# A change to a kernel

A Trainium2 kernel in Tile for eight cores. Each change is traced through the code before it is run; then its result is given, and at the end why.

## The inputs

From the reference program:

~~~python
kernel_name = 'mk_adaln_ffn_d2_seqx_r4_01d0be'
~~~

The reference program's inputs, by name, type and shape, before any split over the cores:

~~~text
x: bfloat16 [16, 256, 256]
cond_1024: bfloat16 [16, 256]
L0_cond_W: bfloat16 [256, 512]
L0_cond_b: bfloat16 [256]
L0_cond_alpha: bfloat16 [256]
L0_ffn_gate_w: bfloat16 [256, 8]
L0_ffn_gate_b: bfloat16 [8]
L0_ffn_w1: bfloat16 [8, 256, 1024]
L0_ffn_b1: bfloat16 [8, 1024]
L0_ffn_w2: bfloat16 [8, 1024, 256]
L0_ffn_b2: bfloat16 [8, 256]
L1_cond_router_w: bfloat16 [8, 256]
L1_cond_router_t_w: bfloat16 [8, 256]
L1_cond_router_bias: bfloat16 [8]
L1_cond_sw1: bfloat16 [512, 256]
L1_cond_sw3: bfloat16 [512, 256]
L1_cond_sw2: bfloat16 [256, 512]
L1_cond_rw1: bfloat16 [8, 128, 256]
L1_cond_rw2: bfloat16 [8, 256, 128]
L1_ffn_w1: bfloat16 [1024, 256]
L1_ffn_b1: bfloat16 [1024]
L1_ffn_w2: bfloat16 [256, 1024]
L1_ffn_b2: bfloat16 [256]
~~~

## The kernel

This version passes the check below. Parts that the changes do not touch are left out, as marked.

~~~python
import concourse.bass as bass
import concourse.tile as tile
from concourse import mybir
from concourse.masks import make_identity
from concourse.libnrt import PhysicalAddress, get_dma_mask_from_physical, logical_to_physical_core_id
BF = mybir.dt.bfloat16
F16 = mybir.dt.float16
F32 = mybir.dt.float32
U32 = mybir.dt.uint32
A = mybir.AluOpType
AF = mybir.ActivationFunctionType
AX = mybir.AxisListType
ET = mybir.EngineType
GROUP = [list(range(8))]
MAGIC = 12582912.0
D = 256
T = 256
NEWTON = 5
def input_shard_spec():
    s = ("core_a", "core_b", "hbm")
    return {"x": (s, None, None), "cond_1024": (s, None)}
def kernel(tc, ins, outs):
    nc = tc.nc
    with tc.sbuf_pool(name="const", bufs=1) as cp:
        K(tc, ins, outs[0], cp).run()
class K:
    def __init__(self, tc, ins, out, cp):
        self.tc, self.nc, self.ins, self.out = tc, tc.nc, ins, out
        self.cp = cp
        nc = tc.nc
        self.V, self.S, self.G, self.PE = nc.vector, nc.scalar, nc.gpsimd, nc.tensor
    def bank(self, shape, dt=F32, name="pt"):
        return self.ps.tile(shape, dt, name=name, tag="b", bufs=self.nb)
    def c(self, shape, dt, name):
        return self.cp.tile(shape, dt, name=name)
    def t(self, shape, dt, name):
        return self.tp.tile(shape, dt, name=name)
    def tc_tile(self, shape, dt, name):
        return self.tp.tile(shape, dt, name=name, bufs=1)
    def run(self):
        with self.tc.sbuf_pool(name="mw", bufs=1) as self.mw:
            self.load()
            self.nb = 2
            with self.tc.psum_pool(name="psh", bufs=1, reuse_waits="tile") as self.ps:
                self.head()
            with self.tc.psum_pool(name="psr", bufs=1, reuse_waits="tile") as self.prt:
                self.route_tiles()
                with self.tc.psum_pool(name="ps0", bufs=1, reuse_waits="tile") as self.ps, self.tc.sbuf_pool(name="rnnp", bufs=1) as self.tp:
                    self.rnn()
                self.nb = 6
                with self.tc.sbuf_pool(name="fall", bufs=1, reuse_waits="tile") as self.tp, self.tc.psum_pool(name="psf", bufs=1, reuse_waits="tile") as self.ps:
                    self.route0()
            with self.tc.sbuf_pool(name="moep", bufs=2, reuse_waits="tile") as self.tp, self.tc.psum_pool(name="ps1", bufs=1, reuse_waits="tile") as self.ps:
                with self.tc.manual_schedule(engines={ET.PE, ET.Activation, ET.DVE, ET.Pool}):
                    self.moe()
        with self.tc.sbuf_pool(name="late", bufs=1, reuse_waits="tile") as self.cp, self.tc.sbuf_pool(name="latet", bufs=3, reuse_waits="tile") as self.tp:
            self.land = self.c([128, 4, 8, D], BF, "land")
            self.pid = self.nc.partition_id()
            self.nb = 4
            with self.tc.psum_pool(name="ps2", bufs=1, reuse_waits="tile") as self.ps:
                with self.tc.manual_schedule(engines={ET.PE, ET.Activation, ET.DVE}):
                    self.cond1()
                    self.quant_x()
                    self.ffn1()
                self.store()
    def load(self):
# ... lines 67 to 82 stand in the diff
        for nm, n in [("L1_ffn_b1", 8), ("L1_ffn_b2", 2), ("L0_ffn_b1", 64), ("L0_ffn_b2", 16)]:
            nc.gpsimd.dma_start(self.vec[r0:r0 + n, :], flat(nm))
            r0 += n
        self.gw = c([128, 2, 8], BF, "gw")
        sy.dma_start(self.gw[:], ins["L0_ffn_gate_w"][:, :].rearrange("(k p) e -> p k e", p=128))
        self.gb_bc = c([128, 8], BF, "gb_bc")
        sy.dma_start(self.gb_bc[:], ins["L0_ffn_gate_b"][None, :].to_broadcast([128, 8]))
        self.w1s = mw([128, 8, 2, 1024], "w1s")
        self.w2s = mw([128, 8, 8, D], "w2s")
        self.f1 = mw([128, 8, D], "f1")
        self.f2 = mw([128, 2, 1024], "f2")
        for e in range(8):
            if e == 2:
                sy.dma_start(self.f1[:], ins["L1_ffn_w1"][:, :].rearrange("(o p) i -> p o i", p=128))
                sy.dma_start(self.f2[:], ins["L1_ffn_w2"][:, :].rearrange("(o p) i -> p o i", p=128))
            sy.dma_start(self.w1s[:, e], ins["L0_ffn_w1"][e].rearrange("(k p) f -> p k f", p=128))
            sy.dma_start(self.w2s[:, e], ins["L0_ffn_w2"][e].rearrange("(k p) f -> p k f", p=128))
        self.s13T = c([128, 2, 8, 128], BF, "s13T")
        self.s2T = c([128, 4, 2, 128], BF, "s2T")
        self.r1T = c([128, 2, 8, 128], BF, "r1T")
# ... lines 103 to 106 left out
        sy.dma_start(self.rb_bc[:], ins["L1_cond_router_bias"][None, :].to_broadcast([128, 8]))
        self.fb2_bc = c([128, D], BF, "fb2_bc")
        sy.dma_start(self.fb2_bc[:], ins["L1_ffn_b2"][None, :].to_broadcast([128, D]))
        self.rw_tok = c([8, 2, D], BF, "rw_tok")
        sy.dma_start(self.rw_tok[:, 0, :], ins["L1_cond_router_w"][:, :])
        sy.dma_start(self.rw_tok[:, 1, :], ins["L1_cond_router_t_w"][:, :])
        m2 = lambda ap: ap.rearrange("p k a b -> p k (a b)")
        sy.dma_start_transpose(m2(self.s13T[:, :, 0:4]), ins["L1_cond_sw1"][:, :])
        sy.dma_start_transpose(m2(self.s13T[:, :, 4:8]), ins["L1_cond_sw3"][:, :])
        sy.dma_start_transpose(m2(self.r1T[:]), ins["L1_cond_rw1"][:, :, :].flatten_outer_dims())
        sy.dma_start_transpose(m2(self.s2T[:]), ins["L1_cond_sw2"][:, :])
        sy.dma_start_transpose(self.r2T[:].rearrange("p a b c -> p (a b c)").unsqueeze(1), ins["L1_cond_rw2"][:, :, :].flatten_outer_dims())
    def head(self):
        c, V, S, G, PE, ident = self.c, self.V, self.S, self.G, self.PE, self.ident
        self.vecT = c([128, 98], F32, "vecT")
        act0 = c([128, 1], F32, "act0")
        V.memset(act0[:], 0.0)
        self.S.activation(act0[:], act0[:], AF.Sigmoid)
        self.wz = wz = c([128, 512], BF, "wz")
        V.memset(wz[:], 0.0)
# ... lines 127 to 135 stand in the diff
        self.nleak = c([128, 2], F32, "nleak")
        self.kleak = c([128, 4], F32, "kleak")
        self.nalpha = c([128, 2], F32, "nalpha")
        V.tensor_scalar(self.leak[:], vecT[:, 2:4], -1.0, 1.0, op0=A.mult, op1=A.add)
        V.tensor_scalar(self.kleak[:, 0:2], self.leak[:], 0.9, None, op0=A.mult)
        V.tensor_scalar(self.kleak[:, 2:4], self.leak[:], -0.9, None, op0=A.mult)
        V.tensor_scalar(self.nleak[:], vecT[:, 2:4], 1.0, -1.0, op0=A.mult, op1=A.add)
        V.tensor_scalar(self.nalpha[:], vecT[:, 2:4], -1.0, None, op0=A.mult)
        self.condb = c([128, 2, 2], BF, "condb")
        V.tensor_copy(self.condb[:].rearrange("p s c -> p (s c)"), vecT[:, 4:8])
        self.c16 = c([128, 2, 2], F16, "c16")
        V.tensor_scalar(self.c16[:].rearrange("p s c -> p (s c)"), vecT[:, 4:8], 6e4, -6e4, op0=A.min, op1=A.max)
        self.lc = c([128, 2, 2], F16, "lc")
        V.tensor_tensor(self.lc[:], self.c16[:], self.leak[:].unsqueeze(1).to_broadcast([128, 2, 2]), A.mult)
        self.xc = c([128, 2, 512], F16, "xc")
        for s in range(2):
            V.tensor_scalar(self.xc[:, :, s * T:(s + 1) * T], self.xT[:, :, s * T:(s + 1) * T], 6e4, -6e4, op0=A.min, op1=A.max)
        self.ident16 = c([128, 128], F16, "ident16")
        V.tensor_copy(self.ident16[:], ident[:])
        self.nid16 = c([128, 128], F16, "nid16")
        V.tensor_scalar(self.nid16[:], ident[:], -1.0, None, op0=A.mult)
        self.dal = c([128, 2, 128], F16, "dal")
        self.dle = c([128, 2, 128], F16, "dle")
        for k in range(2):
            G.tensor_scalar(self.dle[:, k, :], ident[:], self.leak[:, k:k + 1], 0.0, op0=A.mult, op1=A.add)
        for k in range(2):
            G.tensor_scalar(self.dal[:, k, :], ident[:], self.nalpha[:, k:k + 1], 0.0, op0=A.mult, op1=A.add)
        self.Wh16 = c([128, 2, D], F16, "Wh16")
        G.tensor_copy(self.Wh16[:], self.WT[:, 0:2, :])
    def late_consts(self):
        c, V, G, PE, ident = self.c, self.V, self.G, self.PE, self.ident
# ... lines 167 to 171 left out
        G.tensor_copy(self.sel8[:], ident[:8, :8].unsqueeze(2).to_broadcast([8, 8, 128]))
# ... lines 173 to 179 left out
        G.tensor_copy(self.sel16[:], ident[:8, :8].unsqueeze(2).to_broadcast([8, 8, 128]))
        self.iota512 = c([128, 512], F16, "iota512")
        G.iota(self.iota512[:], pattern=[[1, 512]], base=1, channel_multiplier=0, allow_small_or_imprecise_dtypes=True)
        self.iotap = c([128, 8], F32, "iotap")
        G.iota(self.iotap[:], pattern=[[128, 8]], base=1, channel_multiplier=1, allow_small_or_imprecise_dtypes=True)
        self.ones_r = c([1, 128], F32, "ones_r")
        G.memset(self.ones_r[:], 1.0)
        self.identf = c([128, 128], F32, "identf")
        G.tensor_copy(self.identf[:], ident[:])
    def gates(self, s, pg, P):
        PE = self.PE
# ... lines 191 to 197 left out
    def rnn(self):
        V, S, G, PE, t = self.V, self.S, self.G, self.PE, self.t
# ... lines 200 to 204 left out
        prs = [self.ps.tile([128, T], F32, name=f"pr{k}", tag=f"pr{k}", bufs=1) for k in range(2)]
        for s in range(2):
            z = {n: t([128, 2, T], F16, f"{n}{s}") for n in "gufqdmJ"}
            z["H"] = t([128, 2, 258], F16, f"H{s}")
            z["x"] = self.xc[:, :, s * T:(s + 1) * T]
            z["HT"] = self.HT[:, :, s * T:(s + 1) * T]
            z["pg"] = [self.ps.tile([128, 2, T], F32, name=f"pg{s}{k}", tag=f"pg{s}{k}", bufs=1) for k in range(2)]
            z["pr"] = prs
            V.tensor_copy(z["H"][:, :, 1:2], self.c16[:, s, :].unsqueeze(2))
            un.append(z)
        K2 = range(2)
        def xpart(s, it):
            z = un[s]
            for k in K2:
                for j in K2:
                    PE.matmul(z["pg"][k][:, 0, :], self.WT[:, 2 + j, k * 128:(k + 1) * 128], self.xT[:, j, s * T:(s + 1) * T], start=j == 0, stop=it == 0 and j == 1)
        def hpart(s, it):
            z = un[s]
            if it:
                for k in K2:
                    for j in K2:
                        PE.matmul(z["pg"][k][:, 0, :], self.Wh16[:, j, k * 128:(k + 1) * 128], z["H"][:, j, 1:1 + T], start=False, stop=j == 1)
        def sig(s, it, k):
            z = un[s]
            S.activation(z["g"][:, k, :], z["pg"][k][:, 0, :], AF.Sigmoid, bias=self.b0[:, k:k + 1])
        def mulu(s, it, k):
            z = un[s]
            V.tensor_tensor(z["u"][:, k, :], z["g"][:, k, :], z["x"][:, k, :], A.mult)
            if it == 0 and k == 1:
                V.tensor_tensor(z["u"][:, :, 0:1], z["u"][:, :, 0:1], self.lc[:, s, :].unsqueeze(2), A.add)
        def pre(s, it, k):
            z = un[s]
            if not it:
                return
            P = z["H"][:, k, 1:1 + T]
            if it < 3:
# ... lines 241 to 245 left out
        def tanh(s, it, k):
            z = un[s]
            dst = z["HT"] if it == LAST else z["f"]
            S.activation(dst[:, k, :], z["pg"][k][:, 1, :] if it else z["u"][:, k, :], AF.Tanh)
        def sq(s, it, k):
            z = un[s]
            if it < 3:
                S.activation(z["q"][:, k, :], z["f"][:, k, :], AF.Square)
# ... lines 254 to 260 stand in the diff
                return
            PE.matmul(z["pr"][k][:], nid16[:], z["m"][:, k, :] if it == 3 else z["H"][:, k, 2:2 + T], start=True, stop=False)
            PE.matmul(z["pr"][k][:], id16[:], (z["HT"] if it == LAST else z["f"])[:, k, :], start=False, stop=True)
        def jac(s, it, k):
            z = un[s]
            if it < 3:
                a, b = (self.kleak[:, 2 + k:3 + k], self.kleak[:, k:k + 1]) if it == 0 else (self.nleak[:, k:k + 1], self.leak[:, k:k + 1])
                (G if k else V).tensor_scalar(z["J"][:, k, :], z["q"][:, k, :], a, b, op0=A.mult, op1=A.add)
        def scan(s, it, k):
            z = un[s]
            if it == 0:
                V.tensor_tensor_scan(z["H"][:, k, 2:2 + T], z["J"][:, k, :], z["f"][:, k, :], 0.0, op0=A.mult, op1=A.add)
            elif it < 3:
                V.tensor_tensor_scan(z["d"][:, k, :], z["J"][:, k, :], z["pr"][k][:], 0.0, op0=A.mult, op1=A.add)
            else:
                V.tensor_tensor_scan(z["H"][:, k, 2:2 + T], z["J"][:, k, :], z["pr"][k][:], self.vecT[:, 4 + 2 * s + k:5 + 2 * s + k], op0=A.mult, op1=A.add)
        def add(s, it, k):
# ... lines 278 to 287 stand in the diff
                sig(*f, 0)
                sig(*f, 1)
                mulu(*f, 0)
# ... lines 291 to 322 stand in the diff
                    S.copy(self.vecT[:, 8:98], pv[:])
            f = (1, LAST)
            self.route_logits(0)
            hpart(*f)
            rpart(0, LAST, 1)
# ... lines 328 to 334 stand in the diff
            for k in K2:
# ... lines 336 to 342 stand in the diff
                rpart(*f, k)
                S.activation(un[1]["d"][:, k, :], un[1]["pr"][k][:], AF.Square, accum_out=self.res[:, 2 + k:3 + k])
    def converged(self):
        V, PE, c = self.V, self.PE, self.c
        ok = c([128, 4], F32, "okr")
        V.tensor_scalar(ok[:], self.res[:], 1e-4, None, op0=A.is_le)
        pk = self.psr[:, 448:452]
        PE.matmul(pk, self.ones[:], ok[:], start=True, stop=True)
        nok = c([128, 1], F32, "nok")
        V.tensor_reduce(nok[:], pk, AX.X, A.add)
        oki = c([128, 1], mybir.dt.int32, "oki")
        V.tensor_copy(oki[:], nok[:])
        _, v = self.nc.values_load_multi_w_load_instructions(oki[0:1, 0:1], min_val=0, max_val=512, skip_runtime_bounds_check_because="a count of 512 zeros and ones")
        return v[0]
    def slow_rnn(self):
        V, S, G, PE, t, tc = self.V, self.S, self.G, self.PE, self.tc_tile, self.tc
        H = [t([128, 2, 258], F16, f"sH{s}") for s in range(2)]
        g, u, f, q, d = (t([128, 2, T], F16, f"s{n}") for n in "gufqd")
        J = t([128, 2, T], F16, "sJ")
        for s in range(2):
            V.memset(H[s][:], 0.0)
            V.tensor_copy(H[s][:, :, 1:2], self.c16[:, s, :].unsqueeze(2))
        def sweep(s, out):
            pg = self.bank([128, 2, T], F32, "spg")
            pre = self.bank([128, 2, T], F32, "spre")
            self.gates(s, pg, H[s])
            for k in range(2):
                S.activation(g[:, k, :], pg[:, k, :], AF.Sigmoid, bias=self.b0[:, k:k + 1])
            V.tensor_tensor(u[:], g[:], self.xc[:, :, s * T:(s + 1) * T], A.mult)
            for k in range(2):
                V.scalar_tensor_tensor(pre[:, k, :], H[s][:, k, 1:1 + T], self.leak[:, k:k + 1], u[:, k, :], op0=A.mult, op1=A.add)
            S.activation(out, pre[:], AF.Tanh)
        with tc.For_i(0, T):
            for s in range(2):
                sweep(s, f[:])
                V.tensor_tensor(q[:], f[:], f[:], A.mult)
                V.tensor_tensor(u[:], f[:], H[s][:, :, 2:2 + T], A.subtract)
                for k in range(2):
                    V.tensor_scalar(J[:, k, :], q[:, k, :], self.nleak[:, k:k + 1], self.leak[:, k:k + 1], op0=A.mult, op1=A.add)
                    V.tensor_tensor_scan(d[:, k, :], J[:, k, :], u[:, k, :], 0.0, op0=A.mult, op1=A.add)
                V.tensor_tensor(H[s][:, :, 2:2 + T], H[s][:, :, 2:2 + T], d[:], A.add)
                V.tensor_scalar(H[s][:, :, 2:2 + T], H[s][:, :, 2:2 + T], 1.0, -1.0, op0=A.min, op1=A.max)
        for s in range(2):
            sweep(s, self.HT[:, :, s * T:(s + 1) * T])
    def absmax(self, i):
        V = self.V
        if i == 0:
            c = self.c
            self.sw1 = c([128, 8], F32, "sw1")
            self.sw2 = c([128, 2], F32, "sw2")
            self.am2 = c([128, 2, 4], F32, "am2")
        if i < 4:
            V.tensor_reduce(self.sw1[:, i * 2:i * 2 + 2], self.f1[:, i * 2:i * 2 + 2], AX.X, A.max, apply_absolute_value=True)
        else:
            i -= 4
            V.tensor_reduce(self.am2[:, i // 2, (i % 2) * 2:(i % 2) * 2 + 2], self.f2[:, i // 2, (i % 2) * 512:(i % 2) * 512 + 512].rearrange("p (a b) -> p a b", a=2), AX.X, A.max, apply_absolute_value=True)
    def scales(self, w):
        V, c = self.V, self.c
        if w == 0:
            self.isw = c([128, 10], F32, "isw")
            sw, isw = self.sw1, self.isw[:, 0:8]
        else:
            V.tensor_reduce(self.sw2[:], self.am2[:], AX.X, A.max)
            sw, isw = self.sw2, self.isw[:, 8:10]
        V.tensor_scalar(sw[:], sw[:], 1e-8, 1.0 / 127.0, op0=A.max, op1=A.mult)
        V.reciprocal(isw, sw[:])
    def quantise(self, i):
        G, isw = self.G, self.isw
        if i == 0:
            self.q1 = self.mw.tile([128, 8, D], BF, name="q1")
            self.q2w = self.mw.tile([128, 2, 1024], BF, name="q2w")
        q1, q2w = self.q1, self.q2w
        qt = self.t([128, 512], F32, "qt")
        if i < 4:
            for j in range(2):
                o = i * 2 + j
                G.tensor_scalar(qt[:, j * D:(j + 1) * D], self.f1[:, o, :], isw[:, o:o + 1], MAGIC, op0=A.mult, op1=A.add)
            G.tensor_scalar(q1[:, i * 2:i * 2 + 2, :].rearrange("p a b -> p (a b)"), qt[:], -MAGIC, 1.0, op0=A.add, op1=A.mult)
            if i == 3:
                self.nc.sync.dma_start_transpose(self.f1T[:].rearrange("p a b c -> p (a b) c"), q1[:].rearrange("p a b -> p (a b)"))
        else:
            o = i - 4
            sl = (slice(None), o // 2, slice((o % 2) * 512, (o % 2) * 512 + 512))
            G.tensor_scalar(qt[:], self.f2[sl], isw[:, 8 + o // 2:9 + o // 2], MAGIC, op0=A.mult, op1=A.add)
            G.tensor_scalar(q2w[sl], qt[:], -MAGIC, 1.0, op0=A.add, op1=A.mult)
            if o == 3:
                self.nc.sync.dma_start_transpose(self.f2T[:].rearrange("p a b c -> p (a b) c"), q2w[:].rearrange("p a b -> p (a b)"))
    def prep(self):
        c, S, G, PE, ident = self.c, self.S, self.G, self.PE, self.ident
# ... lines 432 to 439 left out
    def diagonals(self):
        G, c = self.G, self.c
        self.dg = c([128, 2, 2, 128], F32, "dgs")
        for j in range(2):
            for k in range(2):
                src = self.isw[:, 8 + k:9 + k] if j else self.sw2[:, k:k + 1]
# ... lines 446 to 448 left out
    def out_scales(self):
        c, S, G, PE = self.c, self.S, self.G, self.PE
        self.swb = c([128, 2, D], F32, "swb")
        pw = self.bank([128, 2, D])
        for j in range(2):
            for k in range(2):
                PE.matmul(pw[:, j, k * 128:(k + 1) * 128], self.ones[:], self.dg[:, j, k, :], start=True, stop=True)
        S.copy(self.swb[:], pw[:])
        self.b2r = c([128, D], F32, "b2r")
        G.tensor_tensor(self.b2r[:], self.swb[:, 1], self.fb2_bc[:], A.mult)
# ... lines 459 to 461 left out
    def top2(self, scores, tiles):
        V = self.V
        mx, ix, ixf, oh = tiles
# ... lines 465 to 476 left out
        self.mx = c([128, 4, 8], F32, "amx")
# ... lines 478 to 481 left out
        self.cnt = c([128, 8], F32, "cnt")
# ... lines 483 to 493 left out
    def route_half(self, s):
        V, S, PE = self.V, self.S, self.PE
# ... lines 496 to 511 left out
    def route_counts(self):
        V, PE, m = self.V, self.PE, self.m
# ... lines 514 to 518 left out
        V.tensor_copy(self.cnt[:], pc)
        PE.matmul(pr, self.upper[:], m[:], start=True, stop=False, skip_group_check=True)
        for t in range(3):
            PE.matmul(pr[:, t + 1:4, :], self.onesb[:], m[:, t, :].unsqueeze(1).to_broadcast([128, 3 - t, 8]), start=False, stop=t == 2, skip_group_check=True)
        V.scalar_tensor_tensor(self.rk1[:], pr, 1.0, m[:], op0=A.add, op1=A.mult)
    def route0(self):
        V, S, G, PE, c, nc = self.V, self.S, self.G, self.PE, self.c, self.nc
# ... lines 526 to 528 left out
        pw = self.bank([128, 512], F32, "pw")
# ... lines 530 to 538 left out
        _, self.cv = nc.values_load_multi_w_load_instructions(self.ii[0:1, 0:8], engines=[ET.PE, ET.Activation, ET.DVE], min_val=1, max_val=512, skip_runtime_bounds_check_because="clamped to the range when written")
    def slots(self):
        V = self.V
        off, pslot, pj, pos = self.slot_tiles
        V.tensor_tensor_scan(off[:], self.ones[:, 0:8], self.cnt[:], 0.0, op0=A.mult, op1=A.add)
        V.tensor_tensor(off[:], off[:], self.cnt[:], A.subtract)
        V.tensor_scalar(self.ii[:, 8:16], off[:], 0.0, 1024.0, op0=A.max, op1=A.min)
        V.tensor_tensor(pslot[:], self.rk1[:], off[:].unsqueeze(1).to_broadcast([128, 4, 8]), A.add)
        V.tensor_tensor(pj[:], self.oh[:], pslot[:].unsqueeze(1).to_broadcast([128, 2, 4, 8]), A.mult)
        V.tensor_reduce(pos[:], pj[:].rearrange("p j t e -> p (j t) e"), AX.X, A.add)
        V.tensor_copy(self.pos16[:], pos[:])
    def positions(self):
        S, PE, c = self.S, self.PE, self.c
        pp = self.bank([8, 128], F16)
        PE.transpose(pp[:], self.pos16[:], self.ident16[:])
        self.posT = c([8, 128], F16, "posT")
        S.copy(self.posT[:], pp[:])
    def positions2(self):
        S, PE, c, posT = self.S, self.PE, self.c, self.posT
        self.posbc = c([128, 2, 512], F16, "posbc")
        for j in range(2):
            pb = self.bank([128, 512])
            for t in range(4):
                PE.matmul(pb[:, t * 128:(t + 1) * 128], self.sel16[:, j * 4 + t, :], posT[:], start=True, stop=True)
            S.copy(self.posbc[:, j, :], pb[:])
    def moe(self):
        nc, V, S, G, PE, c = self.nc, self.V, self.S, self.G, self.PE, self.c
        self.x1b = c([128, 2, 512], BF, "x1b")
        yT = [self.tc_tile([128, 1536], BF, f"yT{k}") for k in range(2)]
        py = [self.ps.tile([128, 512], F32, name=f"py{k}", tag=f"y{k}", bufs=1) for k in range(2)]
# ... lines 569 to 575 stand in the diff
            eng = {"p": PE, "a": S, "v": V}[nm]
            r = eng.shape_register(e % 4)
            eng.move_shape([r], [[(1, self.cv[e])]])
            E[e][nm] = r
        def dy(e, ap, nm):
            if nm not in E[e]:
                width(e, nm)
            return ap.shape_from_register(E[e][nm])
        def onehot(e, ts):
            if ts[0] == 0:
                E[e]["OH"] = self.t([128, 4, 512], BF, "OH")
            for t in ts:
                V.tensor_scalar(dy(e, E[e]["OH"][:, t, :], "v"), dy(e, self.iota512[:], "v"), self.rk1[:, t, e:e + 1], None, op0=A.is_equal)
        def gather(e):
            xs = E[e]["xs"] = self.t([128, 2, 512], BF, "xs")
            for k in range(2):
                px = self.bank([128, 512])
# ... lines 593 to 598 left out
        def up(e, f):
# ... lines 600 to 602 left out
            ph = self.bank([128, 512])
            for k in range(2):
                PE.matmul(dy(e, ph[:], "p"), self.w1s[:, e, k, f * 128:(f + 1) * 128], dy(e, xs[:, k, :], "p"), start=k == 0, stop=k == 1)
            bcol = self.vecT[:, 18 + e * 8 + f:19 + e * 8 + f]
            if f != 4:
                S.activation(dy(e, h1[:, f, :], "a"), dy(e, ph[:], "a"), AF.Relu, bias=bcol)
            else:
                V.tensor_scalar(dy(e, h1[:, f, :], "v"), dy(e, ph[:], "v"), bcol, 0.0, op0=A.add, op1=A.max)
        def down(e, k):
            for f in range(8):
                PE.matmul(dy(e, py[k][:], "p"), self.w2s[:, e, f, k * 128:(k + 1) * 128], dy(e, E[e]["h1"][:, f, :], "p"), start=f == 0, stop=f == 7)
            bcol, dst = self.vecT[:, 82 + e * 2 + k:83 + e * 2 + k], yT[k][:, bass.ds(self.ov[e], 512)]
            if k:
# ... lines 616 to 670 stand in the diff
                for k in range(2):
                    b = h * 2 + i
                    PE.transpose(pt[:, i, k, :], yT[k][:, b * 128:(b + 1) * 128], self.ident[:])
            (S.copy if h % 2 else V.tensor_copy)(ysl[:, h * 2:h * 2 + 2], pt[:])
# ... lines 675 to 681 stand in the diff
        for t in range(4):
            for k in range(2):
                PE.matmul(pl[:, t, :], self.condbc[:, (t // 2) * 2 + k, :], self.rwT[:, 1, k, :], start=k == 0, stop=False)
            for k in range(2):
                PE.matmul(pl[:, t, :], self.x1b[:, k, t * 128:(t + 1) * 128], self.rwT[:, 0, k, :], start=False, stop=k == 1)
        sg = c([128, 4, 8], F32, "sg")
        S.activation(sg[:], pl[:], AF.Tanh, scale=0.5)
        V.tensor_scalar(sg[:], sg[:], 0.5, 0.5, op0=A.mult, op1=A.add)
        sel = c([128, 4, 8], F32, "sel")
        V.tensor_tensor(sel[:], sg[:], self.rb_bc[:].unsqueeze(1).to_broadcast([128, 4, 8]), A.add)
# ... lines 692 to 697 left out
        V.tensor_reduce(den[:], ss[:], AX.X, A.add)
# ... lines 699 to 704 left out
        V.reciprocal(rec[:], rec[:])
        V.tensor_tensor(rec[:], rec[:], ok[:], A.mult)
        bc = lambda a: a[:].unsqueeze(2).to_broadcast([128, 4, 8])
# ... lines 708 to 711 left out
    def spread(self):
        PE = self.PE
        pm = self.ps.tile([8, 512], BF, name="pm", tag="y0", bufs=1)
        for t in range(4):
            PE.transpose(pm[:, t * 128:(t + 1) * 128], self.cb[:, t, :], self.ident[:])
        cT = self.c([8, 512], BF, "cT")
        self.V.tensor_copy(cT[:], pm[:])
        self.wb = self.c([128, 8, 512], BF, "wb")
        nc = self.nc
        dr = nc.dram_tensor("cTd", [8, 512], BF)
        nc.sync.dma_start(dr[:, :], cT[:])
        for j in range(0, 8, 2):
            nc.sync.dma_start(self.wb[:, j:j + 2, :].rearrange("p a b -> p (a b)"), dr[j:j + 2, :].flatten()[None, :].to_broadcast([128, 1024]))
    def warm(self, n):
# ... lines 726 to 748 stand in the diff
        if act:
            S.activation(h[:], src, AF.Identity, scale=scale, bias=bias)
        else:
            V.tensor_scalar(h[:], src, scale, bias, op0=A.mult, op1=A.add)
        V.tensor_scalar(dst, h[:], 1024.0, 1024.0, op0=A.max, op1=A.subtract)
    def cond1(self):
        V, S, PE, c, t = self.V, self.S, self.PE, self.c, self.t
        x1b = self.x1b
        HS = c([128, 12, 512], BF, "HS")
        gl = c([128, 8, 512], BF, "gl")
        self.k1024 = c([128, 1], F32, "k1024")
# ... lines 760 to 797 stand in the diff
            for i in (10, 11):
                acc(i, k)
            V.tensor_reduce(mx2[:, k:k + 1], pys[k][:], AX.X, A.max)
        mx1 = c([128, 1], F32, "mx1")
        V.tensor_reduce(mx1[:], mx2[:], AX.X, A.max)
        self.mx1, self.pys = mx1, pys
# ... lines 804 to 817 stand in the diff
        for i in range(2):
            tt = slice((2 * h + i) * 128, (2 * h + i + 1) * 128)
            for k in range(2):
                PE.matmul(px[:, i, k * 128:(k + 1) * 128], self.xT[:, k, tt], self.ident[:], start=i == 0 and k == 0, stop=False, skip_group_check=True)
            for b in range(8):
                PE.matmul(px[:, i, :], self.OHT[:, b, tt], self.ysl[:, b].rearrange("p k d -> p (k d)"), start=False, stop=i == 1 and b == 7, skip_group_check=True)
        return lambda: V.tensor_tensor(self.x1s[:, 2 * h:2 * h + 2], px[:], self.swb[:, 1].unsqueeze(1).to_broadcast([128, 2, D]), A.mult)
    def ffn1(self):
        V, S, G, PE, c, t = self.V, self.S, self.G, self.PE, self.c, self.t
        hs = c([128, 8, 512], F32, "hs")
        h16 = c([128, 8, 512], F16, "hh")
        hb = c([128, 8, 512], BF, "hb")
# ... lines 830 to 832 left out
        G.tensor_scalar(c1[:], self.sw1[:], self.c0[:, 0:1], 1.0 / 3.0, op0=A.mult, op1=A.mult)
        G.tensor_scalar(rb1[:], self.b1s[:], self.c0[:, 1:2], 3.0, op0=A.mult, op1=A.mult)
        G.tensor_scalar(rb1[:], rb1[:], MAGIC, MAGIC, op0=A.add, op1=A.subtract)
        G.tensor_tensor(rb1[:], rb1[:], c1[:], A.mult)
        for o in range(8):
            p = self.bank([128, 512]) if o < 4 else self.ps.tile([128, 512], F32, name=f"ph{o}", tag="m", bufs=2) if o < 6 else self.ps.tile([128, 512], F32, name=f"ph{o}", tag=f"y{o - 6}", bufs=1)
            for k in range(2):
                PE.matmul(p[:], self.f1T[:, o, k, :], self.qx[:, k, :], start=k == 0, stop=k == 1)
            V.tensor_reduce(hm[:, o:o + 1], p[:], AX.X, A.max)
            S.activation(hs[:, o, :], p[:], AF.Relu, scale=c1[:, o:o + 1], bias=rb1[:, o:o + 1])
        V.tensor_tensor(hm[:], hm[:], c1[:], A.mult)
# ... lines 844 to 883 stand in the diff
    def store(self):
        nc, tc, land = self.nc, self.tc, self.land
# ... lines 886 to 906 stand in the diff
~~~

## The check

Each version is built for the chip and then run in the instruction-level simulator with its race detector on. The run must end, and the outputs must be finite and agree with the reference within bounds. A version can fail by a data race, a semaphore race, a deadlock, NaN or inf, wrong values, a read of memory that it has not written, or a refusal by the build. The simulator fills memory that was never written with NaN and refuses most reads of bytes that still belong to an earlier tile. Tile gives a tile its slot at its first write; tiles of one tag take their slots in the order in which the code first writes them, while other ready work may be reordered; a deadlock over slots is found when the kernel is built.

## Change 1, to the kernel above

~~~diff
--- before.py
+++ after.py
@@ -67,16 +67,21 @@
         nc, ins, c = self.nc, self.ins, self.c
         sy, ac = nc.sync, nc.scalar
         mw = lambda shape, name: self.mw.tile(shape, BF, name=name)
-        self.vec0 = c([8, 128], BF, "vec0")
+        self.vec0 = c([128, 8], BF, "vec0")
         self.vec = c([90, 128], BF, "vec")
         flat = lambda nm: (ins[nm][:, :].flatten() if len(ins[nm].shape) == 2 else ins[nm][:]).rearrange("(n p) -> n p", p=128)
-        ac.dma_start(self.vec0[0:2, :], flat("L0_cond_b"))
-        ac.dma_start(self.vec0[2:4, :], flat("L0_cond_alpha"))
-        ac.dma_start(self.vec0[4:8, :], flat("cond_1024"))
+        col = lambda nm: (ins[nm][:, :].flatten() if len(ins[nm].shape) == 2 else ins[nm][:]).rearrange("(n p) -> p n", p=128)
+        with nc.allow_non_contiguous_dma("a few hundred elements, one per partition"):
+            sy.dma_start(self.vec0[:, 0:2], col("L0_cond_b"))
+            ac.dma_start(self.vec0[:, 2:4], col("L0_cond_alpha"))
+            ac.dma_start(self.vec0[:, 4:8], col("cond_1024"))
         self.xT = c([128, 2, 512], BF, "xT")
-        sy.dma_start_transpose(self.xT[:], ins["x"][:, :, :].flatten_outer_dims())
         self.WT = c([128, 4, D], BF, "WT")
-        sy.dma_start_transpose(self.WT[:], ins["L0_cond_W"][:, :])
+        xf = ins["x"][:, :, :].flatten_outer_dims()
+        sy.dma_start_transpose(self.WT[:, 2:4], ins["L0_cond_W"][:, D:2 * D])
+        sy.dma_start_transpose(self.xT[:, :, 0:T], xf[0:T, :])
+        sy.dma_start_transpose(self.xT[:, :, T:2 * T], xf[T:2 * T, :])
+        sy.dma_start_transpose(self.WT[:, 0:2], ins["L0_cond_W"][:, 0:D])
         self.ident = c([128, 128], BF, "ident")
         make_identity(nc, self.ident[:])
         r0 = 0
@@ -127,9 +132,7 @@
         pw = self.bank([128, 512], F32, "pw")
         for i in range(7):
             PE.matmul(pw[:], wz[:, 0:128], wz[:], start=True, stop=True)
-        pv = self.bank([128, 8], BF)
-        PE.transpose(pv[:], self.vec0[:], ident[:8, :8])
-        V.tensor_copy(self.vecT[:, 0:8], pv[:])
+        V.tensor_copy(self.vecT[:, 0:8], self.vec0[:])
         vecT = self.vecT
         self.b0 = vecT[:, 0:2]
         self.leak = c([128, 2], F32, "leak")
@@ -254,7 +257,7 @@
         def mm(s, it):
             z = un[s]
             if it == 3:
-                V.tensor_tensor(z["m"][:], z["J"][:], z["H"][:, :, 1:1 + T], A.mult)
+                G.tensor_tensor(z["m"][:], z["J"][:], z["H"][:, :, 1:1 + T], A.mult)
         def rpart(s, it, k):
             z = un[s]
             if not it:
@@ -278,10 +281,13 @@
             z = un[s]
             if it in (1, 2):
                 V.tensor_tensor(z["H"][:, k, 2:2 + T], z["H"][:, k, 2:2 + T], z["d"][:, k, :], A.add)
-        def block(b, f):
+        def block(b, f, spare=()):
             jac(*b, 0)
             jac(*b, 1)
+            mm(*f)
             scan(*b, 0)
+            if spare:
+                self.absmax(spare[0])
             hpart(*f)
             rpart(*b, 1)
             if f[1]:
@@ -291,32 +297,37 @@
                 pre(*f, 0)
                 mulu(*f, 1)
                 pre(*f, 1)
+            else:
+                mulu(*f, 0)
+                mulu(*f, 1)
             tanh(*f, 0)
             sq(*f, 0)
             add(*b, 0)
             scan(*b, 1)
             tanh(*f, 1)
             add(*b, 1)
+            if spare:
+                self.absmax(spare[1])
             sq(*f, 1)
-            mm(*f)
             rpart(*f, 0)
             xpart(b[0], b[1] + 1)
         with self.tc.manual_schedule(engines={ET.PE, ET.Activation, ET.DVE, ET.Pool}):
             xpart(0, 0)
             xpart(1, 0)
-            for s in range(2):
-                for k in K2:
-                    sig(s, 0, k)
-                for k in K2:
-                    mulu(s, 0, k)
+            for k in K2:
+                sig(0, 0, k)
+            for k in K2:
+                mulu(0, 0, k)
             for k in K2:
                 tanh(0, 0, k)
                 sq(0, 0, k)
+            for k in K2:
+                sig(1, 0, k)
             for it in range(LAST):
-                block((0, it), (1, it))
-                block((1, it), (0, it + 1))
-                if it == 1:
+                block((0, it), (1, it), (0, 1) if it == 3 else ())
+                if it == 3:
                     self.late_consts()
+                block((1, it), (0, it + 1), (2, 3) if it == 3 else ())
                 if it == 2:
                     pv = self.prt.tile([128, 90], BF, name="pv", tag="ptk", bufs=1)
                     PE.transpose(pv[:], self.vec[:], self.ident[:90, :90])
@@ -328,7 +339,6 @@
             for k in K2:
                 sig(*f, k)
             self.route_half(0)
-            self.absmax(0)
             for k in K2:
                 mulu(*f, k)
                 pre(*f, k)
@@ -336,7 +346,7 @@
                 S.activation(un[0]["d"][:, k, :], un[0]["pr"][k][:], AF.Square, accum_out=self.res[:, k:k + 1])
             for k in K2:
                 tanh(*f, k)
-            self.absmax(1)
+            self.absmax(4)
             self.route_logits(1)
             self.route_half(1)
             for k in K2:
@@ -569,7 +579,7 @@
         OHT = self.OHT = c([128, 8, 512], BF, "OHT")
         ysl = self.ysl = c([128, 8, 2, 128], BF, "ysl")
         act1 = c([128, 1], F32, "act1")
-        S.activation(act1[:], self.cnt[:, 0:1], AF.Silu)
+        S.activation(act1[:], self.cnt[:, 0:1], AF.Gelu)
         _, self.ov = nc.values_load_multi_w_load_instructions(self.ii[0:1, 8:16], engines=[ET.Activation, ET.DVE], min_val=0, max_val=1024, skip_runtime_bounds_check_because="clamped to the range when written")
         E = [dict() for _ in range(8)]
         def width(e, nm):
@@ -616,55 +626,48 @@
                 V.tensor_scalar(dst, py[k][:], bcol, None, op0=A.add)
             else:
                 S.activation(dst, py[k][:], AF.Identity, bias=bcol)
-        def oht_pool(b):
-            G.tensor_scalar(OHT[:, b, :], self.posbc[:, 0, :], self.iotap[:, b:b + 1], 0.0, op0=A.is_equal, op1=A.add)
+        def oht(b):
             o2 = self.t([128, 512], BF, "o2")
-            G.tensor_scalar(o2[:], self.posbc[:, 1, :], self.iotap[:, b:b + 1], 0.0, op0=A.is_equal, op1=A.add)
+            V.tensor_scalar(OHT[:, b, :], self.posbc[:, 0, :], self.iotap[:, b:b + 1], None, op0=A.is_equal)
+            V.tensor_scalar(o2[:], self.posbc[:, 1, :], self.iotap[:, b:b + 1], None, op0=A.is_equal)
             G.tensor_tensor(OHT[:, b, :], OHT[:, b, :], o2[:], A.add)
-        def oht(b):
-            V.tensor_scalar(OHT[:, b, :], self.posbc[:, 0, :], self.iotap[:, b:b + 1], None, op0=A.is_equal)
-            V.scalar_tensor_tensor(OHT[:, b, :], self.posbc[:, 1, :], self.iotap[:, b:b + 1], OHT[:, b, :], op0=A.is_equal, op1=A.add)
         for k in range(2):
             PE.matmul(py[k][:], self.wz[:, 0:128], self.wz[:], start=True, stop=True)
         onehot(0, range(4))
         gather(0)
         onehot(1, range(4))
+        self.scales(0)
+        for i in range(4):
+            self.quantise(i)
         for e in range(8):
             for f in range(8):
                 up(e, f)
                 if e < 6 and f in (1, 5):
                     onehot(e + 2, (0, 1) if f == 1 else (2, 3))
-                if 1 <= e <= 6 and f == 3:
-                    self.absmax(1 + e)
                 if e == 1 and f == 4:
                     self.positions2()
-                    for b in range(5):
-                        oht_pool(b)
-                if e == 3 and f == 7:
-                    self.scales(0)
-                if e == 6 and f == 6:
-                    self.scales(1)
             if e < 7:
                 gather(e + 1)
+            else:
+                pa = [self.bank([128, 512]) for k in range(2)]
+                for k in range(2):
+                    PE.matmul(pa[k][:], self.ident[:], self.xT[:, k, :], start=True, stop=False)
             down(e, 0)
             if e == 0:
                 self.positions()
             down(e, 1)
+            if 1 <= e <= 3:
+                self.absmax(4 + e)
             if e == 3:
-                for i in range(4):
+                self.scales(1)
+                for i in range(4, 8):
                     self.quantise(i)
             if e == 5:
                 self.prep()
-            if e == 6:
-                for i in range(4, 8):
-                    self.quantise(i)
                 self.diagonals()
-            if 2 <= e < 5:
-                oht(e + 3)
-        self.warm(3)
-        pa = [self.bank([128, 512]) for k in range(2)]
-        for k in range(2):
-            PE.matmul(pa[k][:], self.ident[:], self.xT[:, k, :], start=True, stop=False)
+            for b in {2: (0,), 3: (1,), 4: (2, 3), 5: (4, 5), 6: (6, 7)}.get(e, ()):
+                oht(b)
+        self.warm(1)
         for h in range(4):
             pt = self.bank([128, 2, 2, 128], BF)
             for i in range(2):
@@ -675,7 +678,8 @@
         for k in range(2):
             for b in range(8):
                 PE.matmul(pa[k][:], ysl[:, b, k, :], OHT[:, b, :], start=False, stop=b == 7)
-            (V.tensor_copy if k else S.copy)(self.x1b[:, k, :], pa[k][:])
+            S.copy(self.x1b[:, k, 0:256 if k else 512], pa[k][:, 0:256 if k else 512])
+        V.tensor_copy(self.x1b[:, 1, 256:512], pa[1][:, 256:512])
     def route1(self):
         V, S, PE, c = self.V, self.S, self.PE, self.c
         pl = self.bank([128, 4, 8])
@@ -726,23 +730,25 @@
         pw = self.bank([128, 512])
         for i in range(n):
             self.PE.matmul(pw[:], self.wz[:, 0:128], self.wz[:], start=True, stop=True)
-    def global_max(self, mine, tag, meanwhile):
+    def step_size(self, mine, tag, floor, meanwhile):
         V, PE, c, tc = self.V, self.PE, self.c, self.tc
-        ev = c([128, 8, 1], F32, tag + "ev")
-        with tc.collective(replica_groups=GROUP, shared_outs=[ev[:]], sems=1) as cc:
-            inc = cc.remote_dma_broadcast_einops(ev[:], mine, remote_sem=cc.sems[0], repeat="R p f -> S p R f")
+        ev = c([128, 9], F32, tag + "ev")
+        self.G.memset(ev[:, 8:9], floor)
+        land = ev[:, 0:8].unsqueeze(2)
+        with tc.collective(replica_groups=GROUP, shared_outs=[land], sems=1) as cc:
+            inc = cc.remote_dma_broadcast_einops(land, mine, remote_sem=cc.sems[0], repeat="R p f -> S p R f")
             later = meanwhile()
-            cc.wait_inc(cc.sems[0], inc, acquire=[ev[:]])
+            cc.wait_inc(cc.sems[0], inc, acquire=[land])
         mx = c([128, 1], F32, tag + "mx")
-        V.tensor_reduce(mx[:], ev[:].rearrange("p r f -> p (r f)"), AX.X, A.max)
+        V.tensor_reduce(mx[:], ev[:], AX.X, A.max)
         dg = c([128, 128], F32, tag + "dg")
-        V.tensor_scalar(dg[:], self.identf[:], mx[:], None, op0=A.mult)
+        V.tensor_scalar(dg[:], self.identf[:], mx[:], 1.0 / 255.0, op0=A.mult, op1=A.mult)
         p = self.ps.tile([128, 128], F32, name=tag + "p", tag="m", bufs=2)
         PE.matmul(p[:], self.ones[:], dg[:], start=True, stop=True)
-        later()
-        g = c([128, 1], F32, tag + "g")
-        V.tensor_reduce(g[:], p[:], AX.X, A.max)
-        return g
+        g = c([128, 2], F32, tag + "g")
+        V.tensor_reduce(g[:, 0:1], p[:], AX.X, A.max)
+        V.reciprocal(g[:, 1:2], g[:, 0:1])
+        return g, later
     def rounded(self, dst, src, scale, bias, act, n):
         V, S = self.V, self.S
         h = self.t([128, 512], F16, "h16")
@@ -760,38 +766,35 @@
         self.G.memset(self.k1024[:], 1024.0)
         mx2 = c([128, 2], F32, "mx2")
         self.route1()
-        pend = []
-        for j in range(4):
-            pA = self.ps.tile([128, 512], F32, name="pA", tag="m", bufs=2)
-            pB = self.bank([128, 512])
-            for k in range(2):
-                PE.matmul(pA[:], self.s13T[:, k, j, :], x1b[:, k, :], start=k == 0, stop=k == 1)
-            for k in range(2):
-                PE.matmul(pB[:], self.s13T[:, k, 4 + j, :], x1b[:, k, :], start=k == 0, stop=k == 1)
-            a = self.t([128, 512], BF, f"act{j}")
-            S.activation(a[:], pA[:], AF.Silu)
-            pend.append((pB, a))
-        mul = lambda j: V.tensor_tensor(HS[:, 8 + j, :], pend[j][0][:], pend[j][1][:], A.mult)
-        mul(0)
-        for j in range(8):
-            if j == 2:
-                self.spread()
-                self.out_scales()
-                for i in range(1, 4):
-                    mul(i)
-            pA = self.ps.tile([128, 512], F32, name="pA", tag="m", bufs=2)
-            for k in range(2):
-                PE.matmul(pA[:], self.r1T[:, k, j, :], x1b[:, k, :], start=k == 0, stop=k == 1)
-            S.activation(gl[:, j, :], pA[:], AF.Gelu)
-        for j in range(8):
-            V.tensor_tensor(HS[:, j, :], gl[:, j, :], self.wb[:, j, :], A.mult)
-        pys = [self.ps.tile([128, 512], F32, name=f"py{k}", tag=f"y{k}", bufs=1) for k in range(2)]
         order = [8, 9, 10, 11, 0, 1, 2, 3, 4, 5, 6, 7]
         def acc(i, k):
             j = order[i]
             lhsT = self.r2T[:, j, k, :] if j < 8 else self.s2T[:, j - 8, k, :]
             PE.matmul(pys[k][:], lhsT, HS[:, j, :], start=i == 0, stop=i == 11)
-        for i in range(10):
+        for j in range(8):
+            if j == 7:
+                self.spread()
+            pA = self.bank([128, 512])
+            for k in range(2):
+                PE.matmul(pA[:], self.r1T[:, k, j, :], x1b[:, k, :], start=k == 0, stop=k == 1)
+            S.activation(gl[:, j, :], pA[:], AF.Gelu)
+        pys = [self.ps.tile([128, 512], F32, name=f"py{k}", tag=f"y{k}", bufs=1) for k in range(2)]
+        for j in range(4):
+            pA = self.ps.tile([128, 512], F32, name="pA", tag="m", bufs=2)
+            pB = self.bank([128, 512])
+            for k in range(2):
+                PE.matmul(pA[:], self.s13T[:, k, j, :], x1b[:, k, :], start=k == 0, stop=k == 1)
+            for k in range(2):
+                PE.matmul(pB[:], self.s13T[:, k, 4 + j, :], x1b[:, k, :], start=k == 0, stop=k == 1)
+            a = self.t([128, 512], BF, f"act{j}")
+            S.activation(a[:], pA[:], AF.Silu)
+            V.tensor_tensor(HS[:, 8 + j, :], pB[:], a[:], A.mult)
+            if j >= 2:
+                for k in range(2):
+                    acc(j - 2, k)
+        for j in range(8):
+            V.tensor_tensor(HS[:, j, :], gl[:, j, :], self.wb[:, j, :], A.mult)
+        for i in range(2, 10):
             for k in range(2):
                 acc(i, k)
         for k in range(2):
@@ -804,14 +807,15 @@
         self.x1s = c([128, 4, D], F32, "x1s")
     def quant_x(self):
         V, S, PE, c, t = self.V, self.S, self.PE, self.c, self.t
-        g = self.global_max(self.mx1[:], "ga", lambda: self.tokens(0))
-        self.warm(5)
-        self.c0 = c([128, 2], F32, "c0")
-        V.tensor_scalar(self.c0[:, 0:1], g[:], 3e-8, 1.0 / 255.0, op0=A.max, op1=A.mult)
-        V.reciprocal(self.c0[:, 1:2], self.c0[:, 0:1])
+        def meanwhile():
+            self.out_scales()
+            return self.tokens(0)
+        self.c0, later = self.step_size(self.mx1[:], "ga", 3e-8, meanwhile)
+        self.warm(4)
         self.qx = c([128, 2, 512], BF, "qx")
         for k in range(2):
             self.rounded(self.qx[:, k, :], self.pys[k][:], self.c0[:, 1:2], self.k1024[:] if k else 1024.0, k == 1, k)
+        later()
     def tokens(self, h):
         V, PE = self.V, self.PE
         px = self.bank([128, 2, D])
@@ -844,40 +848,39 @@
         V.tensor_tensor(hm[:], hm[:], rb1[:], A.add)
         mx2 = c([128, 1], F32, "mxh")
         V.tensor_reduce(mx2[:], hm[:], AX.X, A.max)
-        g = self.global_max(mx2[:], "gb", lambda: self.tokens(1))
-        self.warm(3)
-        s2c = c([128, 2], F32, "s2c")
-        V.tensor_scalar(s2c[:, 0:1], g[:], 1e-8, 1.0 / 255.0, op0=A.max, op1=A.mult)
-        V.reciprocal(s2c[:, 1:2], s2c[:, 0:1])
+        s2c, later = self.step_size(mx2[:], "gb", 1e-8, lambda: self.tokens(1))
+        self.warm(6)
         bb = c([128, D], F32, "bb")
         G.tensor_scalar(bb[:], self.b2r[:], s2c[:, 1:2], MAGIC, op0=A.mult, op1=A.add)
         G.tensor_scalar(bb[:], bb[:], -MAGIC, s2c[:, 0:1], op0=A.add, op1=A.mult)
-        for h in range(2):
-            G.tensor_tensor(self.x1s[:, 2 * h:2 * h + 2], self.x1s[:, 2 * h:2 * h + 2], bb[:].unsqueeze(1).to_broadcast([128, 2, D]), A.add)
+        bias = lambda h: G.tensor_tensor(self.x1s[:, 2 * h:2 * h + 2], self.x1s[:, 2 * h:2 * h + 2], bb[:].unsqueeze(1).to_broadcast([128, 2, D]), A.add)
+        bias(0)
         po = [self.bank([128, D]) for i in range(4)]
-        def quant(h):
-            cs = slice(h * 256, h * 256 + 256)
-            fin = lambda sl: V.tensor_scalar(hb[:, sl, cs], h16[:, sl, cs], 1024.0, 1024.0, op0=A.max, op1=A.subtract)
-            a, b, v = slice(0, 2), slice(2, 4), slice(4, 8)
-            for sl in (a, b):
-                S.activation(h16[:, sl, cs], hs[:, sl, cs], AF.Identity, scale=s2c[:, 1:2], bias=self.k1024[:])
-            V.tensor_scalar(h16[:, v, cs], hs[:, v, cs], s2c[:, 1:2], 1024.0, op0=A.mult, op1=A.add)
-            for sl in (a, v, b):
-                fin(sl)
+        def quant(cs):
+            for sl, act in ((slice(0, 4), 1), (slice(4, 8), 0)):
+                if act:
+                    S.activation(h16[:, sl, cs], hs[:, sl, cs], AF.Identity, scale=s2c[:, 1:2], bias=self.k1024[:])
+                else:
+                    V.tensor_scalar(h16[:, sl, cs], hs[:, sl, cs], s2c[:, 1:2], 1024.0, op0=A.mult, op1=A.add)
+            for sl in (slice(4, 8), slice(0, 4)):
+                V.tensor_scalar(hb[:, sl, cs], h16[:, sl, cs], 1024.0, 1024.0, op0=A.max, op1=A.subtract)
         def down(i):
-            for n, j in enumerate((0, 1, 4, 5, 6, 7, 2, 3)):
+            for n, j in enumerate((4, 5, 6, 7, 0, 1, 2, 3)):
                 PE.matmul(po[i][:], hb[:, j, i * 128:(i + 1) * 128], self.f2T[:, :, j, :], start=n == 0, stop=n == 7)
         def emit(i):
             tm = t([128, D], F32, "tmo")
             V.scalar_tensor_tensor(tm[:], po[i][:], s2c[:, 0:1], self.x1s[:, i], op0=A.mult, op1=A.add)
             V.tensor_tensor(self.land[:, i, 0], tm[:], self.swb[:, 0], A.mult)
-        quant(0)
+        quant(slice(0, 128))
         down(0)
+        quant(slice(128, 256))
+        later()
+        bias(1)
+        emit(0)
         down(1)
-        quant(1)
-        emit(0)
+        quant(slice(256, 512))
+        emit(1)
         down(2)
-        emit(1)
         down(3)
         emit(2)
         emit(3)
@@ -886,21 +889,22 @@
         ov = self.out[:, :, :].flatten_outer_dims().rearrange("(r t p) d -> p r t d", r=8, p=128)
         isroot = self.pid == 0
         with tc.collective(replica_groups=GROUP, shared_outs=[land[:, h, 1:8] for h in range(4)], sems=4) as cc:
-            for h in range(4):
-                for arm in tc.SwitchCoreId([ET.Pool]):
-                    me = arm.logical % 8
-                    root = arm.logical - me
-                    phys = logical_to_physical_core_id(root, arm.node_id_4, trn_type="TRN2")
-                    pa = PhysicalAddress.from_phys(phys, node_id=arm.node_id_4)
-                    if me:
+            for arm in tc.SwitchCoreId([ET.Pool]):
+                me = arm.logical % 8
+                root = arm.logical - me
+                phys = logical_to_physical_core_id(root, arm.node_id_4, trn_type="TRN2")
+                pa = PhysicalAddress.from_phys(phys, node_id=arm.node_id_4)
+                if me:
+                    for h in range(4):
                         cc.remote_dma(land[:, h, me], land[:, h, 0], remote_sem=cc.sems[h], pid=pa.pnc, routing_id=pa.rid,
                                       dma_engine_mask=get_dma_mask_from_physical(arm.pa.phys, phys))
-                    else:
-                        if h == 0:
-                            cc.wait_entry_barrier(synchronizes=[land[:, i, 1:8] for i in range(4)])
-                        n = 0
-                        for r in range(1, 8):
-                            src = logical_to_physical_core_id(root + r, arm.node_id_4, trn_type="TRN2")
-                            n += bin(get_dma_mask_from_physical(src, phys)).count("1")
+                else:
+                    cc.wait_entry_barrier(synchronizes=[land[:, h, 1:8] for h in range(4)])
+                    n = 0
+                    for r in range(1, 8):
+                        src = logical_to_physical_core_id(root + r, arm.node_id_4, trn_type="TRN2")
+                        n += bin(get_dma_mask_from_physical(src, phys)).count("1")
+                    for h in range(4):
                         cc.wait_inc(cc.sems[h], n, acquire=[land[:, h, 1:8]])
+            for h in range(4):
                 (nc.scalar if h % 2 else nc.sync).dma_start(ov[:, :, h, :], land[:, h], cond=isroot)
~~~

### Trace

1. Hunks in order.
 - load: `vec0` becomes [128, 8], filled by three column DMAs; the `xT` and `WT` transposes are each split in two.
 - head: the PE transpose of `vec0` is replaced by a copy.
 - `mm` moves to Pool.
 - `block`: `mm` earlier, an else arm with `mulu`, `absmax` as `spare`. The start of the RNN and `late_consts` are reordered; `absmax` calls are renumbered.
 - moe: Gelu preload, `oht` split over DVE and Pool, quantisation earlier, `pa` banks taken at e == 7, `warm(1)`, split copies of `pa`.
 - `step_size` replaces `global_max`: `ev` is [128, 9], `g` is [128, 2].
 - cond1: `r1T` loop first, then `s13T`; tags `b`, `m`, `y0`, `y1`.
 - quant_x: `out_scales` goes into `meanwhile`; `later()` runs last.
 - ffn1: three column slices, `later()` and `bias(1)` after `down(0)`.
 - store: one switch instead of four, output DMAs after it.

2. load. The old rows 0-1, 2-3, 4-7 transposed to columns 0:2, 2:4, 4:8. The new `"(n p) -> p n"` writes exactly those, and `V.tensor_copy(self.vecT[:, 0:8], self.vec0[:])` reads 128 by 8. All eight columns are written, and the element-wise pattern sits inside `allow_non_contiguous_dma`. Widths in `WT`: source columns D:2D give k = 2, 3, and 0:D give k = 0, 1. `xT[:, :, 0:T]` is [128, 2, 256] from 256 by 256 rows. All transposes are on `sy`, one stream, so the Trainium skill's DMA page on two transposing streams is not touched. The strided destination resembles `s13T[:, :, 0:4]`. Closed for coverage.

3. `mm` on Pool: does it read a finished `H` and `J`? For f = (0, 3) it is in block((1, 2), (0, 3)). `add(0, 2, k)` ran in block((0, 2), (1, 2)), and `jac` stops at `it < 3`, so `J` is the it = 2 value. `H` is next rewritten by `scan(0, 3)`, which needs `pr`, which needs `m`. Operands are F16 in SBUF, legal for Pool. Tile orders DVE and Pool. Closed.

4. First RNN trips. Unit 0 does sig, mulu, tanh, sq; then `sig(1, 0, k)`. Block((0, 0), (1, 0)) has f[1] == 0, so the else arm issues `mulu(1, 0, 0)` and `mulu(1, 0, 1)`, the latter adding `lc` to column 0 of both halves, before `tanh(1, 0, 0)` reads `u`. At f[1] > 0 the other arm issues them once. `xpart(0, 1)` follows `sig(0, 0)`, so `pg` was read. Closed.

5. `absmax` trips: spare gives 0, 1, then 2, 3 at it == 3; then 4; then `4 + e` for e = 1, 2, 3 gives 5, 6, 7. Does the loop reach it == 3? `LAST` is defined in left-out lines; with `NEWTON = 5` and `mm`, `rpart` special-casing it == 3, a LAST of at least 4 is consistent. i == 0 creates `sw1`, `sw2`, `am2`. `scales(0)` follows 3; `scales(1)` at e == 3 follows 7; `quantise(4..7)` follows it; `diagonals` at e == 5 reads `isw[:, 8:10]` afterwards. Closed. `late_consts` moves to it == 3; of the printed names, `iota512`, `iotap`, `sel16` and `identf` are read later. Its left-out lines cannot be checked.

6. `oht`: b = 0; 1; 2, 3; 4, 5; 6, 7 covers all eight. `posbc` comes at e == 1, f == 4, before e == 2. DVE writes `OHT` and `o2`, Pool adds. With `bufs=2`, `o2` for b = 2 waits for Pool's add of b = 0. Could Pool wait on a later DVE instruction? Its queue before that holds quantise(0..3), which need `scales(0)`, already earlier on DVE; quantise(4..7) need `scales(1)`, which precedes oht(1) on DVE. No cycle.

7. `pa` banks: nb = 6 plus y0, y1 is 8 banks. From e == 7 two slots stay held until the end. Then `warm(1)` takes one, and four `pt` follow, each released by its copy. Live at the worst: 2 + 1 + 3. Is the seventh allocation stuck behind `pa[0]`? A strict rotation would give pt 3 the slot of `pa[0]`, which is read only after pt 3. Tile's scheduler, however, allocates from a free pool, and the `warm` bank is released after a PE write alone. On that basis pt 3 has a slot. This closes on free-pool allocation, and is the thinnest point.

8. Split copies: ScalarE reads `pa[1]` columns 0:256, VectorE 256:512, same bank. The Trainium skill's PSUM page says two reading engines in one bank and quadrant collide. Tile serialises same-bank access by two engines within a tensor, and both reads are of one tile. `x1b[:, 1]` is fully written. Closed.

9. cond1. PE order: `pl`, eight `r1T` groups, with `spread` before j = 7 into `pm` (y0), read by `cT`; then `pys` takes y0. No `acc` comes earlier. At j = 2, `acc(0, k)` uses HS[8], written at j = 0; at j = 3, HS[9]. Then 2..9, and 10, 11 afterwards: start at 0, stop at 11, each k in its own bank. DVE multiplies HS[8..11], then HS[0..7]. The last reader of `wb` waits for its DMA. Closed.

10. `step_size`. Columns 0:8 are landed remotely, column 8 is set by `G.memset`; the bytes are disjoint. `wait_inc(..., acquire=[land])` and the memset both precede `V.tensor_reduce(mx[:], ev[:])`. max(values, floor)/255 across partitions equals the old max then scale. `g` columns 0 and 1 match `c0` and `s2c` uses. `out_scales` writes `swb` before `tokens(0)`'s lambda, the first reader; `b2r` is first read in ffn1. Closed.

11. quant_x holds `px` through `warm(4)`; `later()` comes before any ffn1 bank. In ffn1, nb = 4: `px`, `pw`, then `po[0]` at its first write in `down(0)`, then `later()` frees `px`, then po 1, 2, 3. `po` slots are given at first write, not at the list, so five are never live. Under rotation too, po 2 would take the freed `px`. No deadlock.

12. ffn1 data: `quant` slices 0:128, 128:256, 256:512 precede `down(0)`, `down(1)`, `down(2)`/`down(3)`. `bias(0)` touches `x1s[:, 0:2]`, written in quant_x; `bias(1)` follows the `later()` that writes 2:4, and emit(2), emit(3) follow it. `down` order starts at j = 4 with n == 0 and covers eight. Closed.

13. store. Each sender sends h = 0..3 into `land[:, h, me]` with `sems[h]`. The root takes the entry barrier once, then waits n on each of four separate semaphores; n is the same per-h popcount sum. The output DMAs follow the waits, which acquire `land[:, h, 1:8]`; `land[:, h, 0]` comes from `emit`. No increment meets another's wait. Closed.

14. Weighing: no fault is certain on any path. The riskiest new hold is `pa` across `warm(1)` and four `pt` banks, closed by allocation from free slots; next is the shared reading of `pa[1]`, closed by Tile's bank serialisation. The column-sliced transpose source is a smaller doubt for the build. The forecast is a pass, with a slot deadlock as the main alternative.

Verdict before the run: it passes the check (chance of passing: 77 in 100).

### Result

The version passed the check.

## Why change 1 passed

A near version read memory that it had not written, or went out of bounds:

~~~text
concourse.bass_interp.WorkerFailure: Worker process crashed during simulation: 1 (exit code 1), 2 (exit code 1), 3 (exit code 1), 5 (exit code 1), 7 (exit code 1), 8 (exit code 1)
Worker 1 raised RuntimeError: Attempt to read data for sbuf tensor x1s_1839 (id: 179) accessed memory that's potentially conflicting with
- w2s_125 (line 69, id: 14)
(The other workers' errors are in this exception's `raised`, and on stderr.)
~~~

From that version to this one:

~~~diff
--- before.py
+++ after.py
@@ -854,6 +854,6 @@
         G.tensor_scalar(bb[:], self.b2r[:], s2c[:, 1:2], MAGIC, op0=A.mult, op1=A.add)
         G.tensor_scalar(bb[:], bb[:], -MAGIC, s2c[:, 0:1], op0=A.add, op1=A.mult)
-        for h in range(2):
-            G.tensor_tensor(self.x1s[:, 2 * h:2 * h + 2], self.x1s[:, 2 * h:2 * h + 2], bb[:].unsqueeze(1).to_broadcast([128, 2, D]), A.add)
+        bias = lambda h: G.tensor_tensor(self.x1s[:, 2 * h:2 * h + 2], self.x1s[:, 2 * h:2 * h + 2], bb[:].unsqueeze(1).to_broadcast([128, 2, D]), A.add)
+        bias(0)
         po = [self.bank([128, D]) for i in range(4)]
         def quant(cs):
@@ -876,4 +876,5 @@
         quant(slice(128, 256))
         later()
+        bias(1)
         emit(0)
         down(1)
~~~

The easiest place to break is the second half of `x1s` in `ffn1`. `step_size` now returns the `later` callback instead of calling it, so `tokens(1)`'s lambda, the writer of `x1s[:, 2:4]`, runs only where `ffn1` says `later()`, after `quant(slice(128, 256))`. The bias add reads and rewrites `x1s` in place, so its second half must come after that call. Here `bias(0)` touches only `x1s[:, 0:2]`, written by `later()` in `quant_x`, and `bias(1)` stands directly after `later()`.

The near version kept `for h in range(2):` before `later()`. For h = 1 it read `x1s[:, 2:4]` with no writer yet. `x1s` lies in pool `late`, which opens after `mw` has closed, so the bytes still belonged to `w2s`. The message names a read of `x1s` conflicting with `w2s_125`. It gives no line for the read, but the h = 1 add is the only read of `x1s` there that precedes its writer, and moving that add alone made the version pass. Before the change, `global_max` called `later()` itself, so both halves were written before the loop.

The deciding rule comes from the check's statement and the message: the simulator refuses most reads of bytes that still belong to an earlier tile, and it refused this one. Tile orders accesses from the order written, so it cannot put a later write before an earlier read.

On a chip. No chip run of this version is shown, and a pass in the simulator leaves that open.

The trace in hindsight. The forecast was right. Step 12 decided it: it put `bias(1)` after the `later()` that writes 2:4. Step 14 nevertheless ranked the `pa` banks as riskiest and left this read out.

Step 10: "before `tokens(0)`'s lambda, the first reader" is false. `out_scales` itself reads `swb` earlier, in the `b2r` product, after `S.copy` has written it.

Step 13: "then waits n on each of four separate semaphores" is false. By default `wait_inc` only declares the count; the output DMAs that read `land` wait.

The result settles step 7's doubt: seven `b` tiles in six slots built without deadlock, so strict rotation did not bind. It also settles step 14's doubt about the column-sliced transpose for the build. Step 5's value of `LAST` and the contents of `late_consts` rested on left-out lines.

To carry over. When a change turns an immediate call into a callback run later, find every in-place reader of what the callback writes, and check that each, half by half, now comes after the call.
